# A change to a kernel

A Trainium2 kernel in raw Bass. Each change is traced through the code before it is run; then its result is given, and at the end why.

## The inputs

From the reference program:

~~~python
kernel_name = 'mk_xattn_seq_d2_seqx_r4_96f1b7'
~~~

The reference program's inputs, by name, type and shape:

~~~text
x: float32 [8, 256, 256]
ctx_1024: float32 [8, 256, 256]
L0_xattn_mmha_wq: float32 [256, 256]
L0_xattn_mmha_wq_b: float32 [256]
L0_xattn_mmha_wk: float32 [256, 256]
L0_xattn_mmha_wk_b: float32 [256]
L0_xattn_mmha_wv: float32 [256, 256]
L0_xattn_mmha_wv_b: float32 [256]
L0_xattn_mmha_wo: float32 [256, 256]
L0_xattn_mmha_wo_b: float32 [256]
L0_xattn_mha_wq: float32 [256, 256]
L0_xattn_mha_wq_b: float32 [256]
L0_xattn_mha_wk: float32 [256, 256]
L0_xattn_mha_wk_b: float32 [256]
L0_xattn_mha_wv: float32 [256, 256]
L0_xattn_mha_wv_b: float32 [256]
L0_xattn_mha_wo: float32 [256, 256]
L0_xattn_mha_wo_b: float32 [256]
L0_xattn_ln1_g: float32 [256]
L0_xattn_ln1_b: float32 [256]
L0_xattn_ln2_g: float32 [256]
L0_xattn_ln2_b: float32 [256]
L0_xattn_ln3_g: float32 [256]
L0_xattn_ln3_b: float32 [256]
L0_xattn_ffn_w1: float32 [256, 1024]
L0_xattn_ffn_b1: float32 [1024]
L0_xattn_ffn_w2: float32 [1024, 256]
L0_xattn_ffn_b2: float32 [256]
L1_xattn_sa_wq: float32 [256, 256]
L1_xattn_sa_bq: float32 [256]
L1_xattn_sa_wk: float32 [256, 256]
L1_xattn_sa_bk: float32 [256]
L1_xattn_sa_wv: float32 [256, 256]
L1_xattn_sa_bv: float32 [256]
L1_xattn_sa_wo: float32 [256, 256]
L1_xattn_sa_bo: float32 [256]
L1_xattn_ca_wq: float32 [256, 256]
L1_xattn_ca_bq: float32 [256]
L1_xattn_ca_wk: float32 [256, 256]
L1_xattn_ca_bk: float32 [256]
L1_xattn_ca_wv: float32 [256, 256]
L1_xattn_ca_bv: float32 [256]
L1_xattn_ca_wo: float32 [256, 256]
L1_xattn_ca_bo: float32 [256]
L1_xattn_ln1_g: float32 [256]
L1_xattn_ln1_b: float32 [256]
L1_xattn_ln2_g: float32 [256]
L1_xattn_ln2_b: float32 [256]
L1_xattn_ln3_g: float32 [256]
L1_xattn_ln3_b: float32 [256]
L1_xattn_router_w: float32 [256, 8]
L1_xattn_router_b: float32 [8]
L1_xattn_e_w1: float32 [8, 256, 1024]
L1_xattn_e_b1: float32 [8, 1024]
L1_xattn_e_w2: float32 [8, 1024, 256]
L1_xattn_e_b2: float32 [8, 256]
~~~

## The kernel

This version passes the check below. Parts that the changes do not touch are left out, as marked.

~~~python
from contextlib import ExitStack
import numpy as np
import concourse.bass as bass
from concourse import mybir
F32 = mybir.dt.float32
F32R = mybir.dt.float32r
BF16 = mybir.dt.bfloat16
U32 = mybir.dt.uint32
I32 = mybir.dt.int32
ALU = mybir.AluOpType
ACT = mybir.ActivationFunctionType
AX_X = mybir.AxisListType.X
P = 128
B, S, D = 8, 256, 256
H, DK = 16, 16
FF, E = 1024, 8
TILES = S // P
KC = D // P
FC = FF // P
HPC = H // KC
LANES = 4
TURNS = B // LANES
CALLS = 4
NCALL = CALLS * LANES
ALL_TILES = B * TILES
# ... lines 26 to 28 left out
GROUP = 256
GT = GROUP // P
TOP = 2
REGION = 2 * B * S
EXPERT_TILES = REGION // GROUP
SLOT_TILES = (TOP * B * S + E * (GROUP - 1)) // GROUP
assert SLOT_TILES % 2 == 1
PAIRS = SLOT_TILES // 2
PLACES = SLOT_TILES + 2
# ... lines 38 to 40 left out
LAG = {"scalar": {"ctx": 1, "T": 0.5, "q": 1, "k": 1, "v": 1, "out_T": 0.5, "up": 0.7, "head": 0.3, "shift": 0.5, "final_T": 0.5},
       "vector": {"max": 0.5, "q": 1.7, "k": 1.7, "wo": 1.2, "down": 2, "turn": 0.5, "out": 0.6, "ln": 1.3, "apply": 3, "router": 0.5},
       "gpsimd": {"T": 1, "ln": 1.4},
       "sync": {"ctx": 2, "q": 2, "k": 2, "shift": 1, "store": 1}}
MAX_PACE = 0.75
CAUSAL = (True, False, True, False)
def plan_slot(s):
    steps = []
    if 0 <= s - 3 < NCALL:
        c, lane = divmod(s - 3, LANES)
        steps += [(0.9, "weigh", lane, (c, 3)), (1.3, "out", lane, (c, 1)), (2.5, "turn", lane, c), (3.5, "out_T", lane, c), (5, "wo", lane, c)]
        if c == 1:
            steps += [(5.5, "ln", lane, FFN), (5.5, "apply", lane, FFN), (9.2, "T", lane, FFN)]
            steps += [(10.2 + j, "up", lane, j) for j in range(FC // 2)]
# ... lines 55 to 73 left out
    if 0 <= s - 1 < NCALL:
        c, lane = divmod(s - 1, LANES)
        steps += [(MAX_PACE * h, "max", lane, (c, h)) for h in range(H)]
        steps += [(MAX_PACE * H + 1.4, "shift", lane, c)]
# ... lines 78 to 93 left out
USES = {"ctx": 1, "T": 1, "q": 1, "k": 1, "v": 1, "shift": 1, "turn": 2, "out_T": 1, "wo": 1, "up": 1, "down": 1, "final_T": 1, "router": 1, "rank": 1}
# ... lines 95 to 102 left out
def build(nc, t, out):
    with ExitStack() as ctx:
        def sb(name, shape, dt=F32):
            return ctx.enter_context(nc.sbuf_tensor(name, shape, dt))
        x_rows = nc.dram_tensor("x_rows", [B, S, D], F32).ap()
        slots_x = nc.dram_tensor("slots_x", [X_TILES * GROUP, D], F32).ap()
# ... lines 109 to 117 left out
def attention_part(nc, t, x_rows, slots_x, zeros, ident, minus_half, eps, top, slot_of, next_slot):
    with ExitStack() as ctx:
        def sb(name, shape, dt=F32):
            return ctx.enter_context(nc.sbuf_tensor(name, shape, dt))
# ... lines 122 to 125 left out
        def sem(name):
            return ctx.enter_context(nc.semaphore(name))
        wq = [sb(f"wq{c}", [P, KC, D]) for c in range(CALLS)]
        wk = [sb(f"wk{c}", [P, KC, D]) for c in range(CALLS)]
        wv = [sb(f"wv{c}", [P, KC, D]) for c in range(CALLS)]
        wo = [sb(f"wo{c}", [P, KC, D]) for c in range(CALLS)]
        w1 = sb("w1", [P, KC, FF])
        w2 = sb("w2", [P, FC, D])
        bq = sb("bq", [P, CALLS, KC])
        bk = sb("bk", [P, CALLS, KC])
        b1 = sb("b1", [P, FC])
        bv = sb("bv", [P, CALLS, KC])
        bo = sb("bo", [P, CALLS, D])
        b2 = sb("b2", [P, D])
# ... lines 140 to 143 left out
        gain = {k: sb(f"gain_{k}", [P, D]) for k in post}
        shift = {k: sb(f"shift_{k}", [P, D]) for k in post}
# ... lines 146 to 148 left out
        x = ring(LANES, "x", [P, TILES, D])
# ... lines 150 to 153 left out
        ctx_in = ring(2, "ctx_in", [P, TILES, D])
        h = ring(2, "h", [P, TILES, D])
# ... lines 156 to 161 left out
        before = sb("before", [P, P], BF16)
        ones = sb("ones", [P, P], BF16)
        logits = sb("logits", [P, TILES, E])
        ordered = sb("ordered", [P, TILES, E])
# ... lines 166 to 177 left out
        o = sb("o", [P, TILES, D])
        oT = sb("oT", [P, KC, S])
        hidden = sb("hidden", [P, FC, S])
# ... lines 181 to 184 left out
        centred = sb("centred", [P, TILES, D])
# ... lines 186 to 232 left out
        stored = sem("stored")
        def nth(it, kind, lane, arg):
            return it * TOTAL[kind] + PLACE[kind, lane, arg] + 1
        def filled(it, kind, lane, arg, j=0):
# ... lines 237 to 241 left out
        def bank_uses(it, kind, lane, arg, j=0):
# ... lines 243 to 263 left out
        def _(sp):
            def rows_of(src, it, lane):
                return src.rearrange("b (t p) d -> p (b t) d", p=P)[:, bass.ds((it * LANES + lane) * TILES, TILES), :]
# ... lines 267 to 278 left out
            for w, name in ((w1, "L0_xattn_ffn_w1"), (w2, "L0_xattn_ffn_w2")):
                sp.dma_start(w[:], t[name].rearrange("(k p) n -> p k n", p=P)).then_inc(loaded_ffn, 16)
            sp.wait_ge(consts, 1)
            sp.dma_start(slots_x[E * REGION:E * REGION + GROUP, :].rearrange("(g p) d -> p g d", p=P), zeros[:].unsqueeze(1).to_broadcast([P, GT, D])).then_inc(zeroed, 16)
            def stack_q(it, lane, c):
                buf = (c * LANES + lane) % 3
                sp.wait_ge(q_hi_ready, nth(it, "q", lane, c))
                for half in range(KC):
                    for row in (0, 2 * DK):
                        at = half * 64 + row
                        sp.dma_start(q_stack[buf][at:at + DK].bitcast(F32), q_hi[:, half, :].bitcast(F32)).then_inc(stacked[buf], 16)
                rows = q_stack[buf][3 * DK:3 * DK + 65:64].bitcast(F32)
                sp.dma_start(rows, zeros[0:2].unsqueeze(1).to_broadcast([2, HPC, S])).then_inc(stacked[buf], 16)
                sp.wait_ge(q_lo_ready, nth(it, "q", lane, c))
                for half in range(KC):
                    at = half * 64 + DK
                    sp.dma_start(q_stack[buf][at:at + DK].bitcast(F32), q_lo[:, half, :].bitcast(F32)).then_inc(stacked[buf], 16)
            def stack_k(it, lane, c):
                buf = (c * LANES + lane) % 3
                sp.wait_ge(k_hi_ready, nth(it, "k", lane, c))
                for half in range(KC):
                    for row in (0, DK):
                        at = half * 64 + row
                        sp.dma_start(k_stack[buf][at:at + DK].bitcast(F32), k_hi[:, half, :].bitcast(F32)).then_inc(stacked[buf], 16)
                sp.wait_ge(k_lo_ready, nth(it, "k", lane, c))
                for half in range(KC):
                    at = half * 64 + 2 * DK
                    sp.dma_start(k_stack[buf][at:at + DK].bitcast(F32), k_lo[:, half, :].bitcast(F32)).then_inc(stacked[buf], 16)
            def stack_shift(it, lane, c):
                sp.wait_ge(shift_T_ready, nth(it, "shift", lane, c))
                buf = (c * LANES + lane) % 3
                rows = q_stack[buf][3 * DK:3 * DK + 65:64].bitcast(F32)
                sp.dma_start(rows, neg_max_T[:].bitcast(F32)).then_inc(shift_stacked[buf], 16)
            def next_context(it, lane, _):
                sp.wait_ge(ctx_T_ready, nth(it, "ctx", lane, 0))
                if lane < 2:
                    load_context(it, lane + 2)
                else:
                    load_context((it + 1) % TURNS, lane - 2)
            def store(it, lane, _):
                sp.wait_ge(work_full, filled(it, "final_T", lane, FINAL))
                sp.dma_start(rows_of(x_rows, it, lane), x[lane][:]).then_inc(stored, 16)
            def load(it, lane, when):
                if when == "late":
                    sp.wait_ge(x_free[lane - 2], it + FREE_AT_FIRST)
                    load_x(it, lane)
                else:
                    sp.wait_ge(scattered[lane], SCATTER * (it + 1))
                    load_x((it + 1) % TURNS, lane)
# ... lines 328 to 333 stand in the diff
                sp.wait_ge(scattered[lane], SCATTER * TURNS)
            for i in range(2):
                sp.wait_ge(ctx_loaded[i], 16 * (2 * TURNS + 1))
        @block.gpsimd
        def _(pool):
            pool.memset(ident[:], 0.0)
            pool.memset(minus_half[:], -0.5)
            pool.memset(eps[:], EPS)
            pool.memset(mask_qk[:], 0.0)
            pool.memset(mask_kq[:], 0.0)
            pool.memset(ident_b[:], 0.0)
            pool.memset(zeros[:], 0.0)
            pool.memset(ones[:], 1.0)
            pool.iota(iota_e[:], pattern=[[1, E]], base=0, channel_multiplier=0, allow_small_or_imprecise_dtypes=True)
            pool.iota(next_slot[:], pattern=[[REGION, E]], base=0, channel_multiplier=0, allow_small_or_imprecise_dtypes=True)
            for buf in v:
                pool.memset(buf[:], 1.0)
            pool.memset(k_stack[2][:].bitcast(F32), 1.0)
            pool.memset(q_stack[2][:].bitcast(F32), 0.0)
            pool.drain()
            for m in (ident, ident_b):
                pool.affine_select(out=m[:], in_=m[:], compare_op=ALU.not_equal, fill=1.0, base=0, pattern=[[-1, P]], channel_multiplier=1)
            pool.affine_select(out=before[:], in_=ones[:], compare_op=ALU.is_gt, fill=0.0, base=0, pattern=[[1, P]], channel_multiplier=-1)
            pool.affine_select(out=mask_qk[:], in_=mask_qk[:], compare_op=ALU.is_ge, fill=MASKED, base=0, pattern=[[-1, P]], channel_multiplier=1)
            pool.affine_select(out=mask_kq[:], in_=mask_kq[:], compare_op=ALU.is_ge, fill=MASKED, base=0, pattern=[[1, P]], channel_multiplier=-1)
            pool.drain()
            pool.sem_inc(consts, 1)
            def inverse_root(it, lane, stage):
                pool.wait_ge(var_ready, nth(it, "ln", lane, stage))
                pool.tensor_tensor(var_eps[:], mean_var[:, :, 1], eps[:], ALU.add)
                pool.drain()
                pool.tensor_tensor(rstd[:], var_eps[:], minus_half[:], ALU.pow).then_inc(rstd_ready, 1)
            pool.wait_ge(loaded_rows, 16 * FIRST_ROWS)
            def add_bias(it, lane, stage):
                if stage == 1 and lane == 0:
                    pool.wait_ge(loaded_rest, 16 * REST_ROWS)
                pool.wait_ge(work_full, filled(it, "T", lane, stage))
                row = b2[:] if stage == FFN else bo[:, stage, :]
                pool.tensor_tensor(x[lane][:], x[lane][:], row.unsqueeze(1).to_broadcast([P, TILES, D]), ALU.add).then_inc(x_biased, 1)
            def scatter(it, lane, stage):
                pool.wait_ge(slots_ready, nth(it, "rank", lane, stage))
                pool.sem_inc(gate, 1)
                for i in range(TILES):
                    for j in range(TOP):
                        pool.indirect_dma_start(slots_x, bass.IndirectOffsetOnAxis(ap=slots[lane][:, j, i:i + 1], axis=0), x[lane][:, i, :], None).then_inc(scattered[lane], 16)
            def free_x(it, lane, _):
                pool.wait_ge(scattered[lane], SCATTER * (it + 1))
                pool.sem_inc(x_free[lane - 2], 1)
# ... lines 382 to 384 left out
        def _(pe):
# ... lines 386 to 400 left out
            def rows_T(it, lane, stage):
# ... lines 402 to 404 left out
                else:
                    pe.wait_ge(h_ready, nth(it, "ln", lane, stage))
# ... lines 407 to 414 left out
            def project_q(it, lane, c):
                pe.wait_ge(reordered, c + 1)
                pe.wait_ge(hT_ready, nth(it, "T", lane, c))
                project(it, "q", lane, c, wq, hT[lane % 2])
            def project_k(it, lane, c):
                if not CAUSAL[c]:
                    pe.wait_ge(ctx_T_ready, nth(it, "ctx", lane, 0))
                project(it, "k", lane, c, wk, hT[lane % 2] if CAUSAL[c] else cT[lane])
            def project_rows(it, kind, lane, arg, w, src, chunks):
                dst = take(it, kind, lane, arg)
                for i in range(TILES):
                    for k in range(chunks):
                        last = pe.matmul(dst[:, i * D:(i + 1) * D], src[:, k, i * P:(i + 1) * P], w[:, k, :], start=(k == 0), stop=(k == chunks - 1))
# ... lines 428 to 445 left out
            def shift_T(it, lane, c):
# ... lines 447 to 449 left out
                dst = take(it, "shift", lane, c)
# ... lines 451 to 468 left out
            def weigh_values(it, lane, arg):
# ... lines 470 to 472 left out
                if g == 0:
                    pe.wait_ge(v_ready, nth(it, "v", lane, c))
# ... lines 475 to 493 left out
            def out_T(it, lane, c):
                pe.wait_ge(o_ready, nth(it, "turn", lane, c))
                transpose_rows(take(it, "out_T", lane, c), o).then_inc(work_full, 1)
            def out_project(it, lane, c):
                pe.wait_ge(oT_ready, nth(it, "out_T", lane, c))
                project_rows(it, "wo", lane, c, wo[c], oT, KC)
            def final_T(it, lane, stage):
                pe.wait_ge(h_ready, nth(it, "ln", lane, stage))
                transpose_rows(take(it, "final_T", lane, stage), x[lane]).then_inc(work_full, 1)
            def router(it, lane, stage):
                pe.wait_ge(final_T_ready, nth(it, "final_T", lane, stage))
# ... lines 505 to 509 left out
            def rank(it, lane, stage):
                pe.wait_ge(both_ready, nth(it, "router", lane, stage))
# ... lines 512 to 514 left out
            def up(it, lane, j):
                if j == 0:
                    pe.wait_ge(loaded_ffn, 16 * 2)
                    pe.wait_ge(hT_ready, nth(it, "T", lane, FFN))
# ... lines 519 to 524 left out
            def down(it, lane, _):
                pe.wait_ge(hidden_ready, nth(it, "up", lane, FC // 2 - 1))
                project_rows(it, "down", lane, FFN, w2, hidden, FC)
            with pe.Fori(0, TURNS) as it:
                run(it, {"ctx": ctx_T, "T": rows_T, "q": project_q, "k": project_k, "v": project_v, "max": scores_for_max,
                             "shift": shift_T, "head": scores, "weigh": weigh_values, "turn": turn, "out_T": out_T, "wo": out_project, "up": up, "down": down,
                         "final_T": final_T, "router": router, "rank": rank}, {})
        @block.scalar
        def _(act):
            def load_biases(c, done):
# ... lines 535 to 540 left out
                act.dma_start(bo[:, c, :], t[biases[c].format("o")].partition_broadcast(P)).then_inc(done, 16)
# ... lines 542 to 551 left out
            for k, name in post.items():
                act.dma_start(gain[k][:], t[name + "_g"].partition_broadcast(P)).then_inc(loaded_rest, 16)
                act.dma_start(shift[k][:], t[name + "_b"].partition_broadcast(P)).then_inc(loaded_rest, 16)
            with nc.allow_non_contiguous_dma(reason="1024 biases"):
                act.dma_start(b1[:], t["L0_xattn_ffn_b1"].rearrange("(f p) -> p f", p=P)).then_inc(loaded_rest, 16)
            act.dma_start(b2[:], t["L0_xattn_ffn_b2"].partition_broadcast(P)).then_inc(loaded_rest, 16)
            act.dma_start(router_w[:], t["L1_xattn_router_w"].rearrange("(k p) n -> p k n", p=P)).then_inc(loaded_rest, 16)
            act.dma_start(router_b[:], t["L1_xattn_router_b"].partition_broadcast(P)).then_inc(loaded_rest, 16)
# ... lines 560 to 590 left out
            def shift_T(it, lane, c):
                act.wait_ge(work_full, filled(it, "shift", lane, c))
                act.activation(neg_max_T[:], bank("shift", lane, c)[0:H, 0:S], ACT.Copy).then_inc(shift_T_ready, 1)
                act.drain()
                act.sem_inc(freed("shift", lane, c), 1)
# ... lines 596 to 607 left out
            def up(it, lane, j):
                act.wait_ge(work_full, filled(it, "up", lane, j))
                for m in range(2):
                    f = 2 * j + m
                    act.activation(hidden[:, f, :], bank("up", lane, j)[:, m * S:(m + 1) * S], ACT.Relu, bias=b1[:, f:f + 1])
# ... lines 613 to 623 left out
            with act.Fori(0, TURNS) as it:
                run(it, {"ctx": ctx_T, "v": values, "T": rows_T, "q": hi_part("q", q_hi, bq, q_hi_ready), "k": hi_part("k", k_hi, bk, k_hi_ready),
                              "shift": shift_T, "head": exps, "out_T": out_T, "up": up, "final_T": final_T}, LAG["scalar"])
        @block.vector
        def _(dve):
# ... lines 629 to 654 left out
            def apply_norm(it, lane, stage):
                src = x[lane]
                if stage in post:
                    for i in range(TILES):
                        dve.scalar_tensor_tensor(out=centred[:, i, :], in0=src[:, i, :], scalar=mean_var[:, i, 0:1], in1=gain[stage][:], op0=ALU.subtract, op1=ALU.mult)
                    dve.drain()
                dve.wait_ge(rstd_ready, nth(it, "ln", lane, stage))
                for i in range(TILES):
                    if stage in post:
                        last = dve.scalar_tensor_tensor(out=src[:, i, :], in0=centred[:, i, :], scalar=rstd[:, i:i + 1], in1=shift[stage][:], op0=ALU.mult, op1=ALU.add)
                    else:
                        last = dve.tensor_scalar(h[lane % 2][:, i, :], src[:, i, :], mean_var[:, i, 0:1], rstd[:, i:i + 1], ALU.subtract, ALU.mult)
                last.then_inc(h_ready, 1)
                dve.drain()
            def lo_part(kind, hi, dst, bias, hi_ready, ready):
                def step(it, lane, c):
                    if c == 1 and lane == 0:
                        dve.wait_ge(loaded_rest, 16 * REST_ROWS)
                    dve.wait_ge(hi_ready, nth(it, kind, lane, c))
                    for half in range(KC):
                        dve.scalar_tensor_tensor(out=dst[:, half, :], in0=bank(kind, lane, c)[:, half * S:(half + 1) * S], scalar=bias[:, c, half:half + 1],
                                                 in1=hi[:, half, :].bitcast(F32), op0=ALU.add, op1=ALU.subtract)
# ... lines 677 to 706 left out
            def residual(it, kind, lane, arg, stage):
                dve.wait_ge(work_full, filled(it, kind, lane, arg))
                dve.wait_ge(x_biased, nth(it, "T", lane, stage))
# ... lines 710 to 712 left out
            def choose(it, lane, stage):
# ... lines 714 to 722 left out
                dve.tensor_copy(top[:, bass.ds((it * LANES + lane) * TILES, TILES), :], ordered[:])
# ... lines 724 to 731 left out
            def give_slots(it, lane, stage):
# ... lines 733 to 747 left out
                dve.tensor_copy(slot_of[:, :, bass.ds((it * LANES + lane) * TILES, TILES)], slot_f[:])
            with dve.Fori(0, TURNS) as it:
                run(it, {"ln": norm, "apply": apply_norm, "q": lo_part("q", q_hi, q_lo, bq, q_hi_ready, q_lo_ready), "k": lo_part("k", k_hi, k_lo, bk, k_hi_ready, k_lo_ready),
                              "max": row_max, "out": copy_out, "turn": normalise,
                              "wo": lambda it, lane, c: residual(it, "wo", lane, c, c),
                              "down": lambda it, lane, _: residual(it, "down", lane, FFN, FFN),
                          "router": choose, "rank": give_slots}, LAG["vector"])
def count_residuals():
    place, n = {}, 0
    for _, kind, lane, arg in STEPS:
        if kind in ("wo", "down"):
            place[kind, lane, arg] = n
            n += 1
    return place
X_PLACE = count_residuals()
def moe_part(nc, t, out, x_rows, slots_x, zeros, ident, minus_half, top, slot_of, next_slot):
    with ExitStack() as ctx:
        def sb(name, shape, dt=F32):
            return ctx.enter_context(nc.sbuf_tensor(name, shape, dt))
        def two(name, shape, dt=F32):
            return [sb(f"{name}{i}", shape, dt) for i in range(2)]
        def sem(name):
            return ctx.enter_context(nc.semaphore(name))
        x_all = sb("x_all", [P, ALL_TILES, D])
        b1 = sb("e_b1", [P, E, FC])
        gain = sb("ln3_gain", [P, D])
        shift = sb("ln3_shift", [P, D])
        iota_e = sb("iota_e", [P, E])
        iota_s = sb("iota_s", [P, PLACES])
        counts = sb("counts", [P, E])
        free_slot = sb("free_slot", [P, E], I32)
        tiles_i = sb("tiles_i", [P, E], I32)
        tiles_f = sb("tiles_f", [P, E])
        ends = [sb(f"ends{i}", [P, E]) for i in range(2)]
        past = sb("past", [P, PLACES, E])
        tiles_past = sb("tiles_past", [P, PLACES, E])
        passed = sb("passed", [P, PLACES])
        start = sb("start", [P, PLACES])
        source_f = sb("source_f", [P, PLACES])
        tile_expert = sb("tile_expert", [P, PLACES], I32)
        tile_source = sb("tile_source", [P, PLACES], I32)
        picks = TOP * ALL_TILES
        gap = sb("gap", [P, ALL_TILES, E])
        total = sb("total", [P, ALL_TILES])
        ratio = sb("ratio", [P, ALL_TILES])
        share = sb("share", [P, ALL_TILES, TOP])
        picked_f = sb("picked_f", [P, picks])
        expert_i = sb("expert_i", [P, picks], U32)
        expert_f = sb("expert_f", [P, picks])
        moved = sb("moved", [P, E])
# ... lines 798 to 804 stand in the diff
        b2_e = two("e_b2_", [P, D])
        rows = two("rows", [P, GT, D])
        rows_hi, rows_lo = two("rows_hi", [P, KC, GROUP], F32R), two("rows_lo", [P, KC, GROUP], F32R)
        hidden = sb("e_hidden", [P, FC, GROUP])
        hidden_hi, hidden_lo = two("e_hidden_hi", [P, FC, GROUP], F32R), two("e_hidden_lo", [P, FC, GROUP], F32R)
        result = two("result", [P, GT, D])
        GOT = 4
        got = [sb(f"got{i}", [P, TOP, TILES, D]) for i in range(GOT)]
        stats = sb("e_stats", [P, TILES, 6])
        mean_var = sb("e_mean_var", [P, TILES, 2])
        var_eps = sb("e_var_eps", [P, TILES])
        rstd = sb("e_rstd", [P, TILES])
        centred = sb("centred_e", [P, TILES, D])
        y = two("e_y", [P, TILES, D])
        bank = [ctx.enter_context(nc.psum_tensor(f"moe{i}", [P, 512], F32)) for i in range(8)]
        up_bank, down_bank, turn_bank = bank[0:4], bank[4:6], bank[6:8]
        slots_y = nc.dram_tensor("slots_y", [SLOT_TILES * GROUP, D], F32).ap()
        x_tiles = slots_x.rearrange("(s g p) d -> p (s g) d", p=P, g=GT)
        y_tiles = slots_y.rearrange("(s g p) d -> p (s g) d", p=P, g=GT)
        gate = sem("gate")
        small = sem("small_loaded")
        x_loaded = sem("x_loaded")
        made = sem("made")
        counted = sem("counted")
        tails_zeroed = sem("tails_zeroed")
        gaps, exps = sem("gaps"), sem("exps")
# ... lines 831 to 837 stand in the diff
        w1_lo_ready = sem("w1_lo_ready")
        w2_hi_ready = sem("w2_hi_ready")
        w2_lo_ready = sem("w2_lo_ready")
        rows_T_full = sem("rows_T_full")
        rows_hi_ready = sem("rows_hi_ready")
        rows_lo_ready = sem("rows_lo_ready")
        up_full = sem("up_full")
        hidden_ready = sem("e_hidden_ready")
        hidden_hi_ready = sem("hidden_hi_ready")
        hidden_lo_ready = sem("hidden_lo_ready")
        b1_ready = sem("e_b1_ready")
        down_full = sem("down_full")
        result_ready = sem("result_ready")
        written = [sem(f"written{i}") for i in range(2)]
        gathered = [sem(f"gathered{b}") for b in range(B)]
        summed = sem("summed")
        var_ready, rstd_ready = sem("e_var_ready"), sem("e_rstd_ready")
        y_ready = sem("y_ready")
        y_out = [sem(f"y_out{i}") for i in range(2)]
        SMALL_LOADS = 3
        QUARTERS = FC // 2
        last_tile = SLOT_TILES - 1
        block = ctx.enter_context(nc.Block())
        @block.sync
        def _(sp):
            with nc.allow_non_contiguous_dma(reason="biases"):
                sp.dma_start(b1[:], t["L1_xattn_e_b1"].rearrange("e (f p) -> p e f", p=P)).then_inc(small, 16)
            w1_rows = t["L1_xattn_e_w1"].rearrange("e (k p) n -> p (e k) n", p=P)
            w2_rows = t["L1_xattn_e_w2"].rearrange("e (k p) n -> p (e k) n", p=P)
            def expert(s):
                return sp.value_load(tile_expert[0:1, bass.ds(s, 1)], min_val=0, max_val=E - 1)
            def source(s):
# ... lines 870 to 877 stand in the diff
                sp.dma_start(rows[i][:], x_tiles[:, bass.ds(at * GT, GT), :]).then_inc(rows_loaded[i], 16)
            def write(s, i):
                sp.wait_ge(result_ready, s + 1)
                sp.dma_start(y_tiles[:, bass.ds(s * GT, GT), :], result[i][:]).then_inc(written[i], 16)
# ... lines 882 to 896 stand in the diff
            sp.dma_start(shift[:], t["L1_xattn_ln3_b"].partition_broadcast(P)).then_inc(small, 16)
            def step(n, i, e, at):
                sp.wait_ge(rows_T_full, n + 1)
# ... lines 900 to 905 stand in the diff
                for i in (1, 0):
# ... lines 907 to 920 stand in the diff
                sp.wait_ge(rows_loaded[i], 16 * (PAIRS + 2 - i))
            out_rows = out.rearrange("b (t p) d -> p (b t) d", p=P)
            for b in range(B):
                sp.wait_ge(y_ready, b + 1)
                sp.dma_start(out_rows[:, b * TILES:(b + 1) * TILES, :], y[b % 2][:]).then_inc(y_out[b % 2], 16)
            for i in range(2):
                sp.wait_ge(y_out[i], 16 * (B // 2))
        @block.gpsimd
        def _(pool):
            pool.iota(iota_e[:], pattern=[[1, E]], base=0, channel_multiplier=0, allow_small_or_imprecise_dtypes=True)
# ... lines 931 to 947 stand in the diff
            def inverse_root(b):
                pool.wait_ge(var_ready, b + 1)
                pool.tensor_tensor(rstd[:], var_eps[:], minus_half[:], ALU.pow).then_inc(rstd_ready, 1)
            for b in range(B):
                if b >= GOT:
                    pool.wait_ge(summed, b - GOT + 1)
                for m in range(TILES):
                    for j in range(TOP):
                        at = j * ALL_TILES + b * TILES + m
                        pool.indirect_dma_start(got[b % GOT][:, j, m, :], None, slots_y, bass.IndirectOffsetOnAxis(ap=result_slot[:, at:at + 1], axis=0)).then_inc(gathered[b], 16)
                if b >= 1:
                    inverse_root(b - 1)
            inverse_root(B - 1)
        @block.tensor
        def _(pe):
            def turn(n, i, nth):
                pe.wait_ge(rows_loaded[i], 16 * nth)
                for k in range(KC):
                    for m in range(GT):
                        last = pe.transpose(turn_bank[i][:, k * GROUP + m * P:k * GROUP + (m + 1) * P], rows[i][:, m, k * P:(k + 1) * P], ident[:])
                last.then_inc(rows_T_full, 1)
            def pair_products(dst, lhs, rhs, first, end):
                for m, (a, b) in enumerate(((0, 0), (1, 0), (0, 1))):
                    last = pe.matmul(dst, lhs[a], rhs[b], start=first and m == 0, stop=end and m == 2)
                return last
            def up(n, i):
                pe.wait_ge(rows_lo_ready, n + 1)
                for q in range(QUARTERS):
                    pe.wait_ge(w1_lo_ready, n * QUARTERS + q + 1)
                    if not isinstance(n, int):
                        pe.wait_ge(hidden_ready, (n - 1) * QUARTERS + q + 1)
                    for m in range(2):
                        f = 2 * q + m
                        for k in range(KC):
                            last = pair_products(up_bank[q][:, m * GROUP:(m + 1) * GROUP], [w[i][:, k, f * P:(f + 1) * P] for w in (w1_hi, w1_lo)],
                                                 [r[i][:, k, :] for r in (rows_hi, rows_lo)], k == 0, k == KC - 1)
                    last.then_inc(up_full, 1)
            def down(n, i):
                for m in range(GT):
                    for f in range(FC):
                        if m == 0 and f % 2 == 0:
                            pe.wait_ge(w2_lo_ready, n * QUARTERS + f // 2 + 1)
                            pe.wait_ge(hidden_lo_ready, n * QUARTERS + f // 2 + 1)
                        last = pair_products(down_bank[i][:, m * D:(m + 1) * D], [h[i][:, f, m * P:(m + 1) * P] for h in (hidden_hi, hidden_lo)],
                                             [w[i][:, f, :] for w in (w2_hi, w2_lo)], f == 0, f == FC - 1)
                last.then_inc(down_full, 1)
            turn(0, 0, 1)
            up(0, 0)
            turn(1, 1, 1)
            with pe.Fori(0, PAIRS) as j:
# ... lines 998 to 1004 left out
        def _(act):
            def first_high(i, nth, q):
                if q == 0:
                    act.wait_ge(w1_loaded[i], 16 * nth)
# ... lines 1009 to 1013 left out
            def step(n, i, nth):
                act.wait_ge(b1_ready, n + 1)
                for q in range(QUARTERS):
                    first_high(1 - i, nth, q)
                    if not isinstance(n, int):
                        act.wait_ge(hidden_lo_ready, (n - 1) * QUARTERS + q + 1)
                    act.wait_ge(up_full, n * QUARTERS + q + 1)
# ... lines 1021 to 1028 left out
            for e in range(E):
                at = act.value_load(free_slot[0:1, e:e + 1], min_val=0, max_val=E * REGION - GROUP)
                act.dma_start(slots_x[bass.ds(at, GROUP), :].rearrange("(g p) d -> p g d", p=P), zeros[:].unsqueeze(1).to_broadcast([P, GT, D])).then_inc(tails_zeroed, 16)
            act.wait_ge(gaps, 1)
            act.activation(gap[:].rearrange("p t e -> p (t e)"), gap[:].rearrange("p t e -> p (t e)"), ACT.Exp).then_inc(exps, 1)
            for q in range(QUARTERS):
                first_high(0, 1, q)
            act.wait_ge(gaps, 2)
            act.activation(ratio[:], ratio[:], ACT.Exp).then_inc(exps, 1)
            rows_high(0, 0)
            step(0, 0, 1)
            with act.Fori(0, PAIRS) as j:
                for i in (1, 0):
                    step(j * 2 + 2 - i, i, j + 2)
        @block.vector
        def _(dve):
            def then(_):
                dve.drain()
            wide = [P, ALL_TILES, E]
            then(dve.tensor_copy(free_slot[:], next_slot[:]))
            dve.sem_inc(counted, 1)
            dve.tensor_tensor(gap[:], top[:], top[:, :, 0:1].to_broadcast(wide), ALU.subtract).then_inc(gaps, 1)
            dve.wait_ge(made, 1)
            then(dve.scalar_tensor_tensor(out=counts[:], in0=iota_e[:], scalar=-float(REGION), in1=next_slot[:], op0=ALU.mult, op1=ALU.add))
            then(dve.tensor_scalar(tiles_i[:], counts[:], float(GROUP - 1), None, ALU.add))
            then(dve.tensor_scalar(tiles_i[:], tiles_i[:], GROUP.bit_length() - 1, None, ALU.logical_shift_right))
            dve.tensor_copy(tiles_f[:], tiles_i[:])
            then(dve.tensor_copy(ends[0][:], tiles_i[:]))
            at = 0
            for step in (1, 2, 4):
                dve.tensor_copy(ends[1 - at][:, 0:step], ends[at][:, 0:step])
                then(dve.tensor_tensor(ends[1 - at][:, step:], ends[at][:, step:], ends[at][:, :-step], ALU.add))
                at = 1 - at
            end = ends[at]
            then(dve.tensor_tensor(past[:], end[:].unsqueeze(1).to_broadcast([P, PLACES, E]), iota_s[:].unsqueeze(2).to_broadcast([P, PLACES, E]), ALU.is_le))
            dve.tensor_tensor(tiles_past[:], past[:], tiles_f[:].unsqueeze(1).to_broadcast([P, PLACES, E]), ALU.mult)
            then(dve.tensor_reduce(passed[:], past[:], AX_X, ALU.add))
            dve.tensor_reduce(start[:], tiles_past[:], AX_X, ALU.add)
            dve.tensor_scalar(tile_expert[:], passed[:], float(E - 1), None, ALU.min)
            then(dve.scalar_tensor_tensor(out=source_f[:], in0=passed[:], scalar=float(EXPERT_TILES), in1=iota_s[:], op0=ALU.mult, op1=ALU.add))
            then(dve.tensor_tensor(source_f[:], source_f[:], start[:], ALU.subtract))
            then(dve.tensor_scalar(tile_source[:], source_f[:], float(E * EXPERT_TILES), None, ALU.min))
            dve.sem_inc(tiles_known, 1)
            def fetch_bias(s, i):
                e = dve.value_load(tile_expert[0:1, bass.ds(s, 1)], min_val=0, max_val=E - 1)
                dve.tensor_copy(b1_e[i][:].unsqueeze(1), b1[:, bass.ds(e, 1), :]).then_inc(b1_ready, 1)
            def first_low(s, i, q):
                dve.wait_ge(w1_hi_ready, s * QUARTERS + q + 1)
                cols = slice(q * 2 * P, (q + 1) * 2 * P)
# ... lines 1078 to 1084 stand in the diff
            def hidden_low(n, i, q):
                dve.wait_ge(hidden_hi_ready, n * QUARTERS + q + 1)
                dve.tensor_tensor(hidden_lo[i][:, 2 * q:2 * q + 2, :], hidden[:, 2 * q:2 * q + 2, :], hidden_hi[i][:, 2 * q:2 * q + 2, :].bitcast(F32), ALU.subtract).then_inc(hidden_lo_ready, 1)
            def add_bias(n, i, nth):
                dve.wait_ge(b2_loaded[i], 16 * nth)
                dve.wait_ge(written[i], 16 * nth)
                dve.wait_ge(down_full, n + 1)
                dve.tensor_tensor(result[i][:], down_bank[i][:].rearrange("p (g d) -> p g d", g=GT), b2_e[i][:].unsqueeze(1).to_broadcast([P, GT, D]), ALU.add).then_inc(result_ready, 1)
            def shares():
                dve.wait_ge(exps, 1)
                then(dve.tensor_reduce(total[:], gap[:], AX_X, ALU.add))
                then(dve.reciprocal(total[:], total[:]))
                then(dve.tensor_tensor(gap[:, :, 0:TOP], gap[:, :, 0:TOP], total[:].unsqueeze(2).to_broadcast([P, ALL_TILES, TOP]), ALU.mult))
                dve.tensor_tensor(ratio[:], gap[:, :, 1], gap[:, :, 0], ALU.subtract).then_inc(gaps, 1)
                dve.wait_ge(exps, 2)
                then(dve.tensor_scalar(total[:], ratio[:], 1.0, None, ALU.add))
                then(dve.reciprocal(share[:, :, 0], total[:]))
                then(dve.tensor_tensor(share[:, :, 1], ratio[:], share[:, :, 0], ALU.mult))
            def result_places():
                dve.tensor_copy(picked_f[:], slot_of[:].rearrange("p j t -> p (j t)"))
                then(dve.tensor_scalar(expert_i[:], slot_of[:].rearrange("p j t -> p (j t)"), REGION.bit_length() - 1, None, ALU.logical_shift_right))
                dve.tensor_copy(expert_f[:], expert_i[:])
                then(dve.tensor_tensor(moved[:], end[:], tiles_f[:], ALU.subtract))
                then(dve.scalar_tensor_tensor(out=moved[:], in0=iota_e[:], scalar=-float(EXPERT_TILES), in1=moved[:], op0=ALU.mult, op1=ALU.add))
                shape = [P, picks, E]
                then(dve.tensor_tensor(is_expert[:], expert_f[:].unsqueeze(2).to_broadcast(shape), iota_e[:].unsqueeze(1).to_broadcast(shape), ALU.is_equal))
                then(dve.tensor_tensor(is_expert[:], is_expert[:], moved[:].unsqueeze(1).to_broadcast(shape), ALU.mult))
                then(dve.tensor_reduce(expert_f[:], is_expert[:], AX_X, ALU.add))
                then(dve.scalar_tensor_tensor(out=result_slot[:], in0=expert_f[:], scalar=float(GROUP), in1=picked_f[:], op0=ALU.mult, op1=ALU.add))
                dve.sem_inc(results_known, 1)
            def step(n, i):
                fetch_bias(n + 1, 1 - i)
                for q in range(QUARTERS):
                    first_low(n + 1, 1 - i, q)
                    hidden_low(n, i, q)
                rows_low(n + 1, 1 - i)
                for q in range(QUARTERS):
                    second_low(n, i, q)
            for i in range(2):
                dve.sem_inc(written[i], WRITTEN_AT_FIRST)
            dve.wait_ge(small, 16)
            fetch_bias(0, 0)
            for q in range(QUARTERS):
                first_low(0, 0, q)
            shares()
            rows_low(0, 0)
            step(0, 0)
            result_places()
            with dve.Fori(0, PAIRS) as j:
                for i in (1, 0):
                    n = j * 2 + 2 - i
                    step(n, i)
                    add_bias(n - 1, 1 - i, j + 1)
            add_bias(last_tile, 0, PAIRS + 1)
            dve.wait_ge(small, 16 * SMALL_LOADS)
            dve.wait_ge(x_loaded, 16)
            for b in range(B):
                rows_b = range(b * TILES, (b + 1) * TILES)
                dve.wait_ge(gathered[b], 16 * TOP * TILES)
                for j in range(TOP):
                    for m in rows_b:
                        last = dve.scalar_tensor_tensor(out=x_all[:, m, :], in0=got[b % GOT][:, j, m - b * TILES, :], scalar=share[:, m, j:j + 1], in1=x_all[:, m, :], op0=ALU.mult, op1=ALU.add)
                    if j == TOP - 1:
                        last.then_inc(summed, 1)
                    then(last)
                for m in rows_b:
                    last = dve.bn_stats(stats[:, m - b * TILES, :], x_all[:, m, :])
                then(last)
                for m in range(TILES):
                    last = dve.bn_aggr(mean_var[:, m, :], stats[:, m, :])
                then(last)
                dve.tensor_scalar(var_eps[:], mean_var[:, :, 1], EPS, None, ALU.add).then_inc(var_ready, 1)
                for m in rows_b:
                    last = dve.scalar_tensor_tensor(out=centred[:, m - b * TILES, :], in0=x_all[:, m, :], scalar=mean_var[:, m - b * TILES, 0:1], in1=gain[:], op0=ALU.subtract, op1=ALU.mult)
                then(last)
                dve.wait_ge(rstd_ready, b + 1)
                if b >= 2:
                    dve.wait_ge(y_out[b % 2], 16 * (b // 2))
                for m in range(TILES):
                    last = dve.scalar_tensor_tensor(out=y[b % 2][:, m, :], in0=centred[:, m, :], scalar=rstd[:, m:m + 1], in1=shift[:], op0=ALU.mult, op1=ALU.add)
                last.then_inc(y_ready, 1)
                then(last)
_OUT = ((B, S, D), "float32")
def kernel(**inputs):
    from concourse import bacc
    from concourse.bass_utils import run_bass_kernel_spmd
    nc = bacc.Bacc("TRN2", target_bir_lowering=False, num_devices=1)
    arrays, tensors = {}, {}
    for name, value in inputs.items():
        a = np.ascontiguousarray(value)
        arrays[f"in_{name}"] = a
        tensors[name] = nc.dram_tensor(f"in_{name}", a.shape, mybir.dt.from_np(a.dtype), kind="ExternalInput").ap()
    out = nc.dram_tensor("out_0", _OUT[0], F32, kind="ExternalOutput").ap()
    build(nc, tensors, out)
    r = run_bass_kernel_spmd(nc, [arrays], core_ids=[0])
    return r.results[0]["out_0"]
~~~

## The check

Each version is built for the chip and then run in the instruction-level simulator with its race detector on. The run must end, and the outputs must be finite and agree with the reference within bounds. A version can fail by a data race, a semaphore race, a deadlock, NaN or inf, wrong values, a read of memory that it has not written, or a refusal by the build. The simulator fills memory that was never written with NaN and refuses most reads of bytes that still belong to an earlier tile.

## Change 1, to the kernel above

~~~diff
--- before.py
+++ after.py
@@ -328,6 +328,7 @@
             with sp.Fori(0, TURNS) as it:
                 run(it, {"ctx": next_context, "q": stack_q, "k": stack_k, "shift": stack_shift, "store": store, "load": load}, LAG["sync"])
             sp.wait_ge(zeroed, 16)
+            sp.wait_ge(stored, 16 * B)
             for lane in (0, 1):
                 sp.wait_ge(x_in[lane], 16 * (TURNS + 1))
             for lane in range(LANES):
@@ -798,7 +799,7 @@
         is_expert = sb("is_expert", [P, picks, E])
         result_slot = sb("result_slot", [P, picks], U32)
         w1 = two("e_w1", [P, KC, FF])
-        w2 = sb("e_w2", [P, FC, D])
+        w2 = two("e_w2", [P, FC, D])
         w1_hi, w1_lo = two("e_w1_hi", [P, KC, FF], F32R), two("e_w1_lo", [P, KC, FF], F32R)
         w2_hi, w2_lo = two("e_w2_hi", [P, FC, D], F32R), two("e_w2_lo", [P, FC, D], F32R)
         b1_e = two("e_b1_", [P, FC])
@@ -831,7 +832,7 @@
         tiles_known = sem("tiles_known")
         results_known = sem("results_known")
         w1_loaded = [sem(f"w1_loaded{i}") for i in range(2)]
-        w2_loaded = sem("w2_loaded")
+        w2_loaded = [sem(f"w2_loaded{i}") for i in range(2)]
         b2_loaded = [sem(f"b2_loaded{i}") for i in range(2)]
         rows_loaded = [sem(f"rows_loaded{i}") for i in range(2)]
         w1_hi_ready = sem("w1_hi_ready")
@@ -870,8 +871,8 @@
                 return sp.value_load(tile_source[0:1, bass.ds(s, 1)], min_val=0, max_val=E * EXPERT_TILES)
             def fetch_first(e, i):
                 sp.dma_start(w1[i][:], w1_rows[:, bass.ds(e * KC, KC), :]).then_inc(w1_loaded[i], 16)
-            def fetch_second(e):
-                sp.dma_start(w2[:], w2_rows[:, bass.ds(e * FC, FC), :]).then_inc(w2_loaded, 16)
+            def fetch_second(e, i):
+                sp.dma_start(w2[i][:], w2_rows[:, bass.ds(e * FC, FC), :]).then_inc(w2_loaded[i], 16)
             def fetch_bias(e, i):
                 sp.dma_start(b2_e[i][:].unsqueeze(1), t["L1_xattn_e_b2"][bass.ds(e, 1), :].partition_broadcast(P)).then_inc(b2_loaded[i], 16)
             def fetch_rows(at, i):
@@ -882,15 +883,14 @@
             sp.wait_ge(tiles_known, 1)
             e0, e1 = expert(0), expert(1)
             fetch_first(e0, 0)
-            fetch_second(e0)
+            fetch_second(e0, 0)
             fetch_bias(e0, 0)
             at0, at1 = source(0), source(1)
             sp.wait_ge(tails_zeroed, 16 * E)
             fetch_rows(at0, 0)
             fetch_rows(at1, 1)
             fetch_first(e1, 1)
-            sp.wait_ge(w2_lo_ready, QUARTERS)
-            fetch_second(e1)
+            fetch_second(e1, 1)
             fetch_bias(e1, 1)
             sp.dma_start(x_all[:], x_rows.rearrange("b (t p) d -> p (b t) d", p=P)).then_inc(x_loaded, 16)
             sp.dma_start(gain[:], t["L1_xattn_ln3_g"].partition_broadcast(P)).then_inc(small, 16)
@@ -900,6 +900,8 @@
                 fetch_rows(at, i)
                 sp.wait_ge(w1_lo_ready, (n + 1) * QUARTERS)
                 fetch_first(e, i)
+                sp.wait_ge(w2_lo_ready, (n + 1) * QUARTERS)
+                fetch_second(e, i)
             e2, at2 = expert(2), source(2)
             step(0, 0, e2, at2)
             with sp.Fori(0, PAIRS) as j:
@@ -907,14 +909,13 @@
                     n = j * 2 + 2 - i
                     e, next_e, at = expert(n + 2), expert(n + 1), source(n + 2)
                     step(n, i, e, at)
-                    sp.wait_ge(w2_lo_ready, (n + 1) * QUARTERS)
-                    fetch_second(next_e)
                     write(n - 1, 1 - i)
                     fetch_bias(next_e, 1 - i)
             write(last_tile, 0)
             for i in range(2):
                 sp.wait_ge(w1_loaded[i], 16 * (PAIRS + 2 - i))
-            sp.wait_ge(w2_loaded, 16 * (SLOT_TILES + 1))
+            for i in range(2):
+                sp.wait_ge(w2_loaded[i], 16 * (PAIRS + 2 - i))
             sp.wait_ge(b2_loaded[0], 16 * (PAIRS + 1))
             sp.wait_ge(b2_loaded[1], 16 * (PAIRS + 1))
             for i in range(2):
@@ -931,17 +932,17 @@
             pool.iota(iota_s[:], pattern=[[1, PLACES]], base=0, channel_multiplier=0, allow_small_or_imprecise_dtypes=True)
             pool.drain()
             pool.sem_inc(made, 1)
-            def second_high(s, i):
-                pool.wait_ge(w2_loaded, 16 * (s + 1))
+            def second_high(i, nth):
+                pool.wait_ge(w2_loaded[i], 16 * nth)
                 pool.sem_inc(gate, 1)
                 for q in range(QUARTERS):
-                    pool.tensor_copy(w2_hi[i][:, 2 * q:2 * q + 2, :], w2[:, 2 * q:2 * q + 2, :]).then_inc(w2_hi_ready, 1)
-            second_high(0, 0)
+                    pool.tensor_copy(w2_hi[i][:, 2 * q:2 * q + 2, :], w2[i][:, 2 * q:2 * q + 2, :]).then_inc(w2_hi_ready, 1)
+            second_high(0, 1)
             with pool.Fori(0, PAIRS) as j:
                 for i in (1, 0):
                     n = j * 2 + 2 - i
                     pool.wait_ge(up_full, n * QUARTERS + 1)
-                    second_high(n, i)
+                    second_high(i, j + 2 - i)
             for i in range(2):
                 pool.wait_ge(written[i], 16 * (PAIRS + 1 - i) + WRITTEN_AT_FIRST)
             pool.wait_ge(results_known, 1)
@@ -1078,7 +1079,7 @@
                 dve.tensor_tensor(w1_lo[i][:, :, cols], w1[i][:, :, cols], w1_hi[i][:, :, cols].bitcast(F32), ALU.subtract).then_inc(w1_lo_ready, 1)
             def second_low(s, i, q):
                 dve.wait_ge(w2_hi_ready, s * QUARTERS + q + 1)
-                dve.tensor_tensor(w2_lo[i][:, 2 * q:2 * q + 2, :], w2[:, 2 * q:2 * q + 2, :], w2_hi[i][:, 2 * q:2 * q + 2, :].bitcast(F32), ALU.subtract).then_inc(w2_lo_ready, 1)
+                dve.tensor_tensor(w2_lo[i][:, 2 * q:2 * q + 2, :], w2[i][:, 2 * q:2 * q + 2, :], w2_hi[i][:, 2 * q:2 * q + 2, :].bitcast(F32), ALU.subtract).then_inc(w2_lo_ready, 1)
             def rows_low(n, i):
                 dve.wait_ge(rows_hi_ready, n + 1)
                 dve.tensor_tensor(rows_lo[i][:].rearrange("p k g -> p (k g)"), turn_bank[i][:], rows_hi[i][:].bitcast(F32).rearrange("p k g -> p (k g)"), ALU.subtract).then_inc(rows_lo_ready, 1)
~~~

### Trace

1. The diff, hunk by hunk.
- Attention part, SP: adds `sp.wait_ge(stored, 16 * B)` after the loop.
- Buffers: `w2` goes from one [P, FC, D] tile to two.
- Semaphores: `w2_loaded` becomes two.
- SP helpers: `fetch_second(e, i)` writes `w2[i]` and increments `w2_loaded[i]`.
- SP prologue: `sp.wait_ge(w2_lo_ready, QUARTERS)` is removed before the second w2 load. The `b2_e[1]`, `x_all`, `gain` and `shift` loads stand behind it.
- SP `step`: gains the `w2_lo_ready` wait and `fetch_second(e, i)`.
- SP loop: loses the old wait and fetch; the final waits are split.
- Pool: `second_high(i, nth)` reads `w2[i]` and waits on `w2_loaded[i]`.
- DVE: `second_low` reads `w2[i]`.

2. The `stored` wait. `store` adds 16 per lane and turn. TURNS = 2 and LANES = 4 give 8 stores if each lane stores once a turn, so the total is 128 = 16 * 8. The step plan lines for `store` are left out, but `rows_of(x_rows, it, lane)` covers one batch row per call, and B = 8 rows need eight calls. Waiting for the complete total cannot be met by partial increments. SP issued every store earlier in its own stream, so this wait closes.

3. Space. The added tile costs 8 * 256 * 4 = 8192 bytes per partition. The large MoE tiles are: `x_all` 16384, `w1` 16384, `w2` 16384, the w1 and w2 high and low parts 65536, `hidden` 8192, its high and low parts 32768, `got` 16384, row parts 8192, `rows` 4096, `result` 4096, `y` 4096, `centred` 2048, `b2_e` 2048. These sum to 196608. The small tiles printed add 7208, giving 203816. The outer tiles are declared in left-out lines; their uses imply about 2.2 KB. About 206040 stands against 208 KiB = 212992 (the Trainium skill, SBUF page, gives about 208 KiB usable), so roughly 6.9 KB remains. It fits.

4. Counts on `w2_loaded[i]`. SLOT_TILES = (4096 + 2040) // 256 = 23, PAIRS = 11, PLACES = 25, QUARTERS = 4. Buffer 0 receives tiles 0, 2, ..., 24, which is 13 loads; buffer 1 receives 1, 3, ..., 23, which is 12. The final waits ask for 16 * (11 + 2 - i), so 13 and 12. On Pool, n = 1 has i = 1, j = 0, nth = 1; n = 2 has i = 0, nth = 2; n = 11 has j = 5, i = 1, nth = 6; n = 22 has j = 10, i = 0, nth = 12. Each is the right load. `expert(n + 2)` at n = 22 reads place 24, inside 25. Counts agree.

5. Can SP overwrite `w2[i]` while it is read? Tile n + 2 is fetched after `w2_lo_ready` reaches (n + 1) * 4. That needs all four `second_low(n, i, q)`, each of which waited for `w2_hi_ready` of its quarter, so the Pool copies of tile n finished too. The same chain shows that Pool passed its wait for load nth before load nth + 1 is issued. Only one load per semaphore is in flight, so this pair closes.

6. Can Pool now run ahead and overwrite `w2_hi[i]`? Pool waits `up_full` at n * 4 + 1. The DVE reader `second_low(n - 2)` is finished, because load n waited for (n - 1) * 4 of `w2_lo_ready`. The PE reader is `down(n - 2)`. The PE loop body is left out; its order is not touched by the diff, and the `up_full` wait is unchanged. Nothing printed breaks it.

7. Deadlock? At SP `step(0, 0, e2, at2)` the new wait is for `w2_lo_ready` 4. DVE `step(0, 0)` reaches `second_low(0)` after needing w1 of tile 1, rows of tile 1 and w2 of tile 0, all issued before. For n = 1, `second_low(1)` needs w2 of tile 1, issued in the prologue; `first_low(2)` needs w1 of tile 2, issued in SP `step(0)`. At n = 22, `second_low(22)` needs the w2 fetched at SP `step(20)`. No cycle appears.

8. The removed prologue wait: what else did it order? Behind it come `x_all` on `x_loaded`, and then two loads on a shared semaphore:
`sp.dma_start(gain[:], ...).then_inc(small, 16)` and `sp.dma_start(shift[:], ...).then_inc(small, 16)`.
The first increment of `small` comes from the b1 load at the head of SP's stream. DVE has `dve.wait_ge(small, 16)` before `fetch_bias(0, 0)`, which reads `b1`. Can gain's increments meet that wait?
Before the change, gain was issued after `w2_lo_ready` reached 4. DVE produces those four in `step(0, 0)`, which follows `dve.wait_ge(small, 16)` in its stream. So the wait had passed before gain could start.
After the change, the waits SP passes before gain are `tiles_known` >= 1 and `tails_zeroed` >= 128. DVE raises `tiles_known` before its wait on `small`. `tails_zeroed` comes from ACT DMAs whose addresses need only `free_slot`, made at the start of DVE's work. Neither comes after the wait on `small`, and SP never waits on `small` in the printed stretch from `tiles_known` to gain.

9. Does queue order on SP save it? The Trainium skill's DMA page states that completion is not FIFO per issuing engine, and that with two DMAs in flight on one semaphore a wait can pass on the later one's engine increments while the earlier has not landed. The b1 load is also a strided one, with its last dimension not contiguous. With `small` able to collect from b1, gain and shift, the value 16 no longer identifies b1. That makes a semaphore race, with an unordered read of `b1` by `fetch_bias` behind it. The later `dve.wait_ge(small, 16 * SMALL_LOADS)` asks for 48, the full total, and is sound.

10. `x_all` moved earlier too. Its DRAM source is guarded by the new `stored` wait, and its readers wait on `x_loaded` 16, a single load. `b2_e[1]` is on its own semaphore with the count unchanged: 1 + 11 = 12 loads per buffer. Both close.

11. Weighing. The double buffer itself holds in counts, reuse and space. The fault is the lost ordering between DVE's wait for `small` >= 16 and the gain and shift increments. It is structural, present whatever the DMA timing, and a detector that checks which increments can meet a wait should report it at or near that wait. The data race on `b1` follows from it and ranks second. The forecast is a semaphore race.

Verdict before the run: it fails with a semaphore race (chance of passing: 7 in 100).

### Result

The version failed with a semaphore race.

~~~text
SemaphoreRace: SP (I-10583) increments semaphore 162:small_loaded from 16 to 32 and is not ordered after DVE (I-11708)'s wait for it >= 16, which can be met by SP (I-10491) (incremented it to 16) and also by this update: on hardware the wait may pass after either.
~~~

## Trying a fix

Step 8 found this fault. I-11708 is DVE's `dve.wait_ge(small, 16)`, I-10491 the b1 load, and I-10583 (16 to 32) the gain load. Gain must follow b1's landing; an SP wait there supplies that order and covers shift too, keeping w2's early load.

~~~diff
--- before.py
+++ after.py
@@ -894,4 +894,5 @@
             fetch_bias(e1, 1)
             sp.dma_start(x_all[:], x_rows.rearrange("b (t p) d -> p (b t) d", p=P)).then_inc(x_loaded, 16)
+            sp.wait_ge(small, 16)
             sp.dma_start(gain[:], t["L1_xattn_ln3_g"].partition_broadcast(P)).then_inc(small, 16)
             sp.dma_start(shift[:], t["L1_xattn_ln3_b"].partition_broadcast(P)).then_inc(small, 16)
~~~

Gain and shift now start after all 16 of b1's increments, the ones DVE's wait counts, so neither can stand in for b1. The total stays 48. SP issued b1 earlier and nothing else has touched `small`, so the new wait cannot deadlock. No space or semaphore is added. The remaining risk is a second fault hidden behind this one, likeliest in the left-out PE loop or the reuse of w2's high part; the printed counts show none. Chance of passing: 88 in 100.

The patched version passed the check.

The pass confirms that the wait on `small` before the gain load closes the reported race; the patched version was not run on a chip. The patch cures the fault. Against change 1 it gives up one overlap: gain, shift and SP's work up to its first `w1_lo_ready` wait now stand behind the landing of `b1`; what follows that wait already came after DVE's wait on `small`. Giving `b1` its own semaphore would have kept that overlap. Both halves of the double buffer remain.

## Why change 1 failed

The deciding rule is that an increment which a wait did not count is safe when it is ordered after the wait, or after the increments that the wait counted. In change 1 the gain and shift loads have neither order. Before it, the `w2_lo_ready` wait gave the first; the patch gives the second. The ground is the Trainium skill's DMA page, as step 9 uses it. On a chip, `fetch_bias` could copy a partly landed `b1` (not run).

The trace in hindsight. The forecast was right. Step 8 decided it, by asking what else the removed `w2_lo_ready` wait had ordered; step 9 added the completion rule. The counts in steps 4 and 10 recompute: 23 tiles, 11 pairs, 13 and 12 w2 loads, 12 bias loads per buffer.

Step 3 guessed the outer tiles, step 2 lacked the plan lines for `store`, and step 6 lacked the PE loop body. The patched version keeps the double buffer and the `stored` wait, and its pass settles those doubts for the check. The second fault that step 9 named, the unordered read of `b1`, did not appear in the message. It is closed in the patched version, where only `b1` can bring `small` to 16.

To carry over. When a change removes a wait in front of DMA loads, list every later load on that queue and its semaphore; if a wait on any engine asks for only part of that semaphore's total, check that something still orders the later loads that it does not count after that wait, or after the increments it counts.
